# The query feature map elu(q)+1 of the four tower layers, split over GpSimd and VectorE, and an activation table preload on ScalarE

A Trainium2 kernel in raw Bass, reviewed for correctness before it was run.

## The reference

~~~python
import numpy as np
import jax
import jax.numpy as jnp
def _softmax(x, axis=-1):
    return jax.nn.softmax(x, axis=axis)
def _gelu(x):
    return jax.nn.gelu(x, approximate=True)
def _silu(x):
    return jax.nn.silu(x)
def _sigmoid(x):
    return jax.nn.sigmoid(x)
def _layernorm(x, axis=-1, eps=1e-05):
    m = jnp.mean(x, axis=axis, keepdims=True)
    v = jnp.var(x, axis=axis, keepdims=True)
    return (x - m) / jnp.sqrt(v + eps)
def _scatter_add(tgt, idx, src, axis=0):
    return tgt.at[idx].add(src)
def _segment_sum(src, seg, n):
    return jax.ops.segment_sum(src, seg, n)
kernel_name = 'mk_lm_tower_d1_tok_ids512_r4_524c9d'
def setup_inputs(seed: int=0):
    np.random.seed(seed)
    _w = jnp.asarray
    def _rec_inputs():
        import jax
        import jax.numpy as jnp
        _rk = jax.random.key(seed)
        x = jax.random.randint(jax.random.fold_in(_rk, 1), (128, 128), 0, 31999, jnp.int32)
        return x
    x = _rec_inputs()
    def _L0_tok_setup():
        import jax, jax.numpy as jnp
        import numpy as np
        D_MODEL = 128
        HEADS = 8
        DFF = 512
        LAYERS = 4
        VOCAB = 8000
        MAX_LEN = 1024
        BATCH = 4
        SEQ = 1024
        EPS_LN = 0.001
        EPS_ATTN = 1e-06
        def positional_encoding(length, depth):
            half = depth // 2
            positions = np.arange(length)[:, None]
            depths = np.arange(half)[None, :] / half
            angle_rads = positions * (1.0 / 10000.0 ** depths)
            pe = np.concatenate([np.sin(angle_rads), np.cos(angle_rads)], axis=-1)
            return jnp.asarray(pe, dtype=jnp.float32)
        def _layer_norm(x, g, b):
            m = jnp.mean(x, axis=-1, keepdims=True)
            v = jnp.mean(jnp.square(x - m), axis=-1, keepdims=True)
            return (x - m) * jax.lax.rsqrt(v + EPS_LN) * g + b
        def _encoder_forward(tokens, emb, pos_enc, Wq, bq, Wk, bk, Wv, bv, Wo, bo, ln1_g, ln1_b, W1, b1, W2, b2, ln2_g, ln2_b):
            B, S = tokens.shape
            x = emb[tokens] * jnp.sqrt(jnp.float32(D_MODEL)) + pos_enc[None, :S, :]
            for i in range(LAYERS):
                q = jax.nn.elu((x @ Wq[i] + bq[i]).reshape(B, S, HEADS, -1)) + 1.0
                k = jax.nn.elu((x @ Wk[i] + bk[i]).reshape(B, S, HEADS, -1)) + 1.0
                v = (x @ Wv[i] + bv[i]).reshape(B, S, HEADS, -1)
                key_sum = jnp.sum(k, axis=-1, keepdims=True)
                weighted = jnp.sum(k * v, axis=-1, keepdims=True)
                ctx = q * weighted / (q * key_sum + EPS_ATTN)
                attn = ctx.reshape(B, S, D_MODEL) @ Wo[i] + bo[i]
                x = _layer_norm(x + attn, ln1_g[i], ln1_b[i])
                h = jax.nn.relu(x @ W1[i] + b1[i]) @ W2[i] + b2[i]
                x = _layer_norm(x + h, ln2_g[i], ln2_b[i])
            return x
        key = jax.random.key(seed)
        ks = jax.random.split(key, 8)
        s = 0.02
        L, d = (LAYERS, D_MODEL)
        w = lambda k, shape: jax.random.normal(k, shape, jnp.float32) * s
        return {'tokens': jax.random.randint(ks[0], (BATCH, SEQ), 0, VOCAB), 'emb': w(ks[1], (VOCAB, d)), 'pos_enc': positional_encoding(MAX_LEN + 2, d), 'Wq': w(ks[2], (L, d, d)), 'bq': jnp.zeros((L, d), jnp.float32), 'Wk': w(ks[3], (L, d, d)), 'bk': jnp.zeros((L, d), jnp.float32), 'Wv': w(ks[4], (L, d, d)), 'bv': jnp.zeros((L, d), jnp.float32), 'Wo': w(ks[5], (L, d, d)), 'bo': jnp.zeros((L, d), jnp.float32), 'ln1_g': jnp.ones((L, d), jnp.float32), 'ln1_b': jnp.zeros((L, d), jnp.float32), 'W1': w(ks[6], (L, d, DFF)), 'b1': jnp.zeros((L, DFF), jnp.float32), 'W2': w(ks[7], (L, DFF, d)), 'b2': jnp.zeros((L, d), jnp.float32), 'ln2_g': jnp.ones((L, d), jnp.float32), 'ln2_b': jnp.zeros((L, d), jnp.float32)}
    _L0_tok_all = _L0_tok_setup()
    _L0_tok_in = {k: v for k, v in _L0_tok_all.items() if k in ('emb', 'pos_enc', 'Wq', 'bq', 'Wk', 'bk', 'Wv', 'bv', 'Wo', 'bo', 'ln1_g', 'ln1_b', 'W1', 'b1', 'W2', 'b2', 'ln2_g', 'ln2_b')}
    del _L0_tok_all
    def _L0_attn_setup():
        import jax, jax.numpy as jnp
        import numpy as np
        D = 128
        H = 4
        DK = D // 2
        DV = D
        HK = DK // H
        HV = DV // H
        GATE_LOW_RANK = 16
        GATE_LOGIT_NORMALIZER = 16.0
        LN_EPS = 1e-05
        def _gla(x, Wq, Wk, Wv, Wg, Wgk1, Wgk2, bgk2, Wo):
            B, S, _ = x.shape
            q = (x @ Wq).reshape(B, S, H, HK) * HK ** (-0.5)
            k = (x @ Wk).reshape(B, S, H, HK)
            v = (x @ Wv).reshape(B, S, H, HV)
            g = (x @ Wg).reshape(B, S, H, HV)
            gk = jax.nn.log_sigmoid(x @ Wgk1 @ Wgk2 + bgk2) / GATE_LOGIT_NORMALIZER
            gk = gk.reshape(B, S, H, HK)
            def step(h, inp):
                q_t, k_t, v_t, gk_t = inp
                h = jnp.exp(gk_t)[..., None] * h + k_t[..., None] * v_t[..., None, :]
                o_t = jnp.einsum('bhk,bhkv->bhv', q_t, h)
                return (h, o_t)
            h0 = jnp.zeros((B, H, HK, HV), x.dtype)
            xs = (q.swapaxes(0, 1), k.swapaxes(0, 1), v.swapaxes(0, 1), gk.swapaxes(0, 1))
            _, o = jax.lax.scan(step, h0, xs)
            o = o.swapaxes(0, 1)
            mu = o.mean(-1, keepdims=True)
            var = ((o - mu) ** 2).mean(-1, keepdims=True)
            o = (o - mu) * jax.lax.rsqrt(var + LN_EPS)
            o = o * jax.nn.silu(g)
            return o.reshape(B, S, DV) @ Wo
        key = jax.random.key(seed)
        ks = jax.random.split(key, 9)
        B, S = (2, 4096)
        g = lambda k, shape, scale: jax.random.normal(k, shape, dtype=jnp.float32) * scale
        return {'x': g(ks[0], (B, S, D), 1.0), 'Wq': g(ks[1], (D, DK), D ** (-0.5)), 'Wk': g(ks[2], (D, DK), D ** (-0.5)), 'Wv': g(ks[3], (D, DV), D ** (-0.5)), 'Wg': g(ks[4], (D, DV), D ** (-0.5)), 'Wgk1': g(ks[5], (D, GATE_LOW_RANK), D ** (-0.5)), 'Wgk2': g(ks[6], (GATE_LOW_RANK, DK), GATE_LOW_RANK ** (-0.5)), 'bgk2': jnp.zeros((DK,), jnp.float32), 'Wo': g(ks[7], (DV, D), DV ** (-0.5))}
    _L0_attn_all = _L0_attn_setup()
    _L0_attn_in = {k: v for k, v in _L0_attn_all.items() if k in ('Wq', 'Wk', 'Wv', 'Wg', 'Wgk1', 'Wgk2', 'bgk2', 'Wo')}
    del _L0_attn_all
    def _L0_ffn_setup():
        import jax, jax.numpy as jnp
        import numpy as np
        CAPACITY_FACTOR = 1.2
        key = jax.random.key(seed)
        k1, k2, k3 = jax.random.split(key, 3)
        B, S, D, E = (8, 1024, 128, 16)
        x = jax.random.normal(k1, (B, S, D), dtype=jnp.float32)
        switch_w = jax.random.normal(k2, (E, D), dtype=jnp.float32) * 0.02
        switch_b = jnp.zeros((E,), dtype=jnp.float32)
        expert_w = jax.random.normal(k3, (E, D, D), dtype=jnp.float32) * 0.02
        expert_b = jnp.zeros((E, D), dtype=jnp.float32)
        return {'x': x, 'switch_w': switch_w, 'switch_b': switch_b, 'expert_w': expert_w, 'expert_b': expert_b}
    _L0_ffn_all = _L0_ffn_setup()
    _L0_ffn_in = {k: v for k, v in _L0_ffn_all.items() if k in ('switch_w', 'switch_b', 'expert_w', 'expert_b')}
    del _L0_ffn_all
    return {'x': x, 'L0_tok_emb': _L0_tok_in['emb'], 'L0_tok_pos_enc': _L0_tok_in['pos_enc'], 'L0_tok_Wq': _L0_tok_in['Wq'], 'L0_tok_bq': _L0_tok_in['bq'], 'L0_tok_Wk': _L0_tok_in['Wk'], 'L0_tok_bk': _L0_tok_in['bk'], 'L0_tok_Wv': _L0_tok_in['Wv'], 'L0_tok_bv': _L0_tok_in['bv'], 'L0_tok_Wo': _L0_tok_in['Wo'], 'L0_tok_bo': _L0_tok_in['bo'], 'L0_tok_ln1_g': _L0_tok_in['ln1_g'], 'L0_tok_ln1_b': _L0_tok_in['ln1_b'], 'L0_tok_W1': _L0_tok_in['W1'], 'L0_tok_b1': _L0_tok_in['b1'], 'L0_tok_W2': _L0_tok_in['W2'], 'L0_tok_b2': _L0_tok_in['b2'], 'L0_tok_ln2_g': _L0_tok_in['ln2_g'], 'L0_tok_ln2_b': _L0_tok_in['ln2_b'], 'L0_attn_Wq': _L0_attn_in['Wq'], 'L0_attn_Wk': _L0_attn_in['Wk'], 'L0_attn_Wv': _L0_attn_in['Wv'], 'L0_attn_Wg': _L0_attn_in['Wg'], 'L0_attn_Wgk1': _L0_attn_in['Wgk1'], 'L0_attn_Wgk2': _L0_attn_in['Wgk2'], 'L0_attn_bgk2': _L0_attn_in['bgk2'], 'L0_attn_Wo': _L0_attn_in['Wo'], 'L0_ffn_switch_w': _L0_ffn_in['switch_w'], 'L0_ffn_switch_b': _L0_ffn_in['switch_b'], 'L0_ffn_expert_w': _L0_ffn_in['expert_w'], 'L0_ffn_expert_b': _L0_ffn_in['expert_b']}
def reference(x, L0_tok_emb, L0_tok_pos_enc, L0_tok_Wq, L0_tok_bq, L0_tok_Wk, L0_tok_bk, L0_tok_Wv, L0_tok_bv, L0_tok_Wo, L0_tok_bo, L0_tok_ln1_g, L0_tok_ln1_b, L0_tok_W1, L0_tok_b1, L0_tok_W2, L0_tok_b2, L0_tok_ln2_g, L0_tok_ln2_b, L0_attn_Wq, L0_attn_Wk, L0_attn_Wv, L0_attn_Wg, L0_attn_Wgk1, L0_attn_Wgk2, L0_attn_bgk2, L0_attn_Wo, L0_ffn_switch_w, L0_ffn_switch_b, L0_ffn_expert_w, L0_ffn_expert_b):
    import jax
    import jax.numpy as jnp
    def _L0_tok_ref(tokens, emb, pos_enc, Wq, bq, Wk, bk, Wv, bv, Wo, bo, ln1_g, ln1_b, W1, b1, W2, b2, ln2_g, ln2_b):
        import jax, jax.numpy as jnp
        import numpy as np
        D_MODEL = 128
        HEADS = 8
        DFF = 512
        LAYERS = 4
        VOCAB = 8000
        MAX_LEN = 1024
        BATCH = 4
        SEQ = 1024
        EPS_LN = 0.001
        EPS_ATTN = 1e-06
        def positional_encoding(length, depth):
            half = depth // 2
            positions = np.arange(length)[:, None]
            depths = np.arange(half)[None, :] / half
            angle_rads = positions * (1.0 / 10000.0 ** depths)
            pe = np.concatenate([np.sin(angle_rads), np.cos(angle_rads)], axis=-1)
            return jnp.asarray(pe, dtype=jnp.float32)
        def _layer_norm(x, g, b):
            m = jnp.mean(x, axis=-1, keepdims=True)
            v = jnp.mean(jnp.square(x - m), axis=-1, keepdims=True)
            return (x - m) * jax.lax.rsqrt(v + EPS_LN) * g + b
        def _encoder_forward(tokens, emb, pos_enc, Wq, bq, Wk, bk, Wv, bv, Wo, bo, ln1_g, ln1_b, W1, b1, W2, b2, ln2_g, ln2_b):
            B, S = tokens.shape
            x = emb[tokens] * jnp.sqrt(jnp.float32(D_MODEL)) + pos_enc[None, :S, :]
            for i in range(LAYERS):
                q = jax.nn.elu((x @ Wq[i] + bq[i]).reshape(B, S, HEADS, -1)) + 1.0
                k = jax.nn.elu((x @ Wk[i] + bk[i]).reshape(B, S, HEADS, -1)) + 1.0
                v = (x @ Wv[i] + bv[i]).reshape(B, S, HEADS, -1)
                key_sum = jnp.sum(k, axis=-1, keepdims=True)
                weighted = jnp.sum(k * v, axis=-1, keepdims=True)
                ctx = q * weighted / (q * key_sum + EPS_ATTN)
                attn = ctx.reshape(B, S, D_MODEL) @ Wo[i] + bo[i]
                x = _layer_norm(x + attn, ln1_g[i], ln1_b[i])
                h = jax.nn.relu(x @ W1[i] + b1[i]) @ W2[i] + b2[i]
                x = _layer_norm(x + h, ln2_g[i], ln2_b[i])
            return x
        return _encoder_forward(tokens, emb, pos_enc, Wq, bq, Wk, bk, Wv, bv, Wo, bo, ln1_g, ln1_b, W1, b1, W2, b2, ln2_g, ln2_b)
    def _L0_attn_ref(x, Wq, Wk, Wv, Wg, Wgk1, Wgk2, bgk2, Wo):
        import jax, jax.numpy as jnp
        import numpy as np
        D = 128
        H = 4
        DK = D // 2
        DV = D
        HK = DK // H
        HV = DV // H
        GATE_LOW_RANK = 16
        GATE_LOGIT_NORMALIZER = 16.0
        LN_EPS = 1e-05
        def _gla(x, Wq, Wk, Wv, Wg, Wgk1, Wgk2, bgk2, Wo):
            B, S, _ = x.shape
            q = (x @ Wq).reshape(B, S, H, HK) * HK ** (-0.5)
            k = (x @ Wk).reshape(B, S, H, HK)
            v = (x @ Wv).reshape(B, S, H, HV)
            g = (x @ Wg).reshape(B, S, H, HV)
            gk = jax.nn.log_sigmoid(x @ Wgk1 @ Wgk2 + bgk2) / GATE_LOGIT_NORMALIZER
            gk = gk.reshape(B, S, H, HK)
            def step(h, inp):
                q_t, k_t, v_t, gk_t = inp
                h = jnp.exp(gk_t)[..., None] * h + k_t[..., None] * v_t[..., None, :]
                o_t = jnp.einsum('bhk,bhkv->bhv', q_t, h)
                return (h, o_t)
            h0 = jnp.zeros((B, H, HK, HV), x.dtype)
            xs = (q.swapaxes(0, 1), k.swapaxes(0, 1), v.swapaxes(0, 1), gk.swapaxes(0, 1))
            _, o = jax.lax.scan(step, h0, xs)
            o = o.swapaxes(0, 1)
            mu = o.mean(-1, keepdims=True)
            var = ((o - mu) ** 2).mean(-1, keepdims=True)
            o = (o - mu) * jax.lax.rsqrt(var + LN_EPS)
            o = o * jax.nn.silu(g)
            return o.reshape(B, S, DV) @ Wo
        return _gla(x, Wq, Wk, Wv, Wg, Wgk1, Wgk2, bgk2, Wo)
    def _L0_ffn_ref(x, switch_w, switch_b, expert_w, expert_b):
        import jax, jax.numpy as jnp
        import numpy as np
        CAPACITY_FACTOR = 1.2
        B, S, D = x.shape
        E = switch_w.shape[0]
        N = B * S
        xf = x.reshape(N, D)
        logits = xf @ switch_w.T + switch_b
        probs = jax.nn.softmax(logits, axis=-1)
        route_probs = jnp.max(probs, axis=-1)
        routes = jnp.argmax(probs, axis=-1)
        oh = jax.nn.one_hot(routes, E, dtype=jnp.int32)
        pos = jnp.take_along_axis(jnp.cumsum(oh, axis=0), routes[:, None], axis=1)[:, 0] - 1
        capacity = int(CAPACITY_FACTOR * N / E)
        keep = pos < capacity
        buf = jnp.zeros((E, capacity, D), dtype=xf.dtype).at[routes, pos].set(xf)
        y = jnp.einsum('ecd,efd->ecf', buf, expert_w) + expert_b[:, None, :]
        gathered = y[routes, jnp.minimum(pos, capacity - 1)]
        out = jnp.where(keep[:, None], gathered, xf) * route_probs[:, None]
        return out.reshape(B, S, D)
    h = _L0_tok_ref(x, L0_tok_emb, L0_tok_pos_enc, L0_tok_Wq, L0_tok_bq, L0_tok_Wk, L0_tok_bk, L0_tok_Wv, L0_tok_bv, L0_tok_Wo, L0_tok_bo, L0_tok_ln1_g, L0_tok_ln1_b, L0_tok_W1, L0_tok_b1, L0_tok_W2, L0_tok_b2, L0_tok_ln2_g, L0_tok_ln2_b)
    h = h + _L0_attn_ref(_layernorm(h, axis=-1), L0_attn_Wq, L0_attn_Wk, L0_attn_Wv, L0_attn_Wg, L0_attn_Wgk1, L0_attn_Wgk2, L0_attn_bgk2, L0_attn_Wo)
    h = h + _L0_ffn_ref(_layernorm(h, axis=-1), L0_ffn_switch_w, L0_ffn_switch_b, L0_ffn_expert_w, L0_ffn_expert_b)
    return h
_drawn_inputs = setup_inputs
def setup_inputs(seed=0):
    import zlib
    import numpy as np
    out = dict(_drawn_inputs(seed))
    spreads = {'L0_tok_bq': (0.0, 2.0),
     'L0_tok_bk': (0.0, 0.8),
     'L0_tok_bv': (0.0, 0.48),
     'L0_tok_bo': (0.0, 0.1),
     'L0_tok_ln1_g': (1.0, 0.2),
     'L0_tok_ln1_b': (0.0, 0.1),
     'L0_tok_b1': (0.0, 0.1),
     'L0_tok_b2': (0.0, 0.1),
     'L0_tok_ln2_g': (1.0, 0.2),
     'L0_tok_ln2_b': (0.0, 0.1),
     'L0_attn_bgk2': (0.0, 0.305),
     'L0_ffn_switch_b': (0.0, 0.1),
     'L0_ffn_expert_b': (0.0, 0.8)}
    factors = {'L0_tok_Wq': 64.0, 'L0_tok_Wk': 6.337, 'L0_ffn_expert_w': 4.703}
    for name, (base, spread) in spreads.items():
        noise = np.random.default_rng([zlib.crc32(name.encode()), seed]).standard_normal(out[name].shape)
        drawn = base * np.exp(spread * noise) if base else spread * noise
        out[name] = jnp.asarray(drawn.astype(out[name].dtype))
    for name, factor in factors.items():
        out[name] = (out[name] * factor).astype(out[name].dtype)
    return out
~~~

## The kernel before

This version passed the check below.

Parts that the change does not touch are left out, as marked.

~~~python
from contextlib import ExitStack
import concourse.bass as bass
from concourse import mybir
F32 = mybir.dt.float32
BF16 = mybir.dt.bfloat16
I32 = mybir.dt.int32
U32 = mybir.dt.uint32
ALU = mybir.AluOpType
ACT = mybir.ActivationFunctionType
AX_X = mybir.AxisListType.X
P = 128
D = 128
LAYERS = 4
HEAD = 16
DFF = 512
FB = DFF // P
S = 128
SEQS = 4
TILE = SEQS * S
STREAMS = 2
GH = 4
GK = 16
GV = 32
HALF = S // 2
E = 16
ROW = D + 4
CHUNKS = 10
SLOTS = CHUNKS * P
FAR = 1.0e6
LAG = 4
VEC = ["bq", "bk", "bv", "bo", "ln1_g", "ln1_b", "b2", "ln2_g", "ln2_b", "b1_0", "b1_1", "b1_2", "b1_3"]
NV = len(VEC)
STAGES = ["embed"]
# ... lines 34 to 42 left out
def build(nc, tok, emb, pos, wq, wk, wv, wo, w1, w2, vec, gq, gk, gv, gg, gk1_t, gk2, gb, go, go_t, sw, sb, ew, eb, out):
    VOCAB = emb.shape[0]
    B = tok.shape[1] - STREAMS * SEQS
    N = B * S
    TILES = B // SEQS
    PAIRS = TILES // STREAMS
    CAP = int(1.2 * N / E)
    assert CAP <= SLOTS and E * SLOTS < FAR and N < FAR
    with ExitStack() as ctx:
        def sbuf(name, shape, dt=F32):
            return ctx.enter_context(nc.sbuf_tensor(name, shape, dt))
        def sem(name):
            return ctx.enter_context(nc.semaphore(name))
        slots_dram = nc.dram_tensor("slot_rows", (E * SLOTS, ROW), F32, kind="Internal").ap()
# ... lines 57 to 74 left out
        vecs = sbuf("vecs", [P, LAYERS * NV])
        zcol = sbuf("zcol", [P, 6, LAYERS])
        zb1 = sbuf("zb1", [P, LAYERS, FB])
        zmix = sbuf("zmix", [P, LAYERS])
# ... lines 79 to 117 left out
        ek = per_stream("ek", [P, TILE])
        qf = per_stream("qf", [P, TILE])
        kf = per_stream("kf", [P, TILE])
        kv = per_stream("kv", [P, TILE])
# ... lines 122 to 152 left out
        banks = [[ctx.enter_context(nc.psum_tensor(f"bank{s}{i}", [P, 512], F32)) for i in range(4)]
                 for s in range(STREAMS)]
        mn, lsp, G, dG, dX, eQ, eK, eX = eq, ek, t, u, rs, qf, kf, kv
        Q, K0, K1, V, gl, sg, gsil = cx, sq, n1, eq, ek, x, x
        load_w = sem("load_w")
# ... lines 158 to 172 left out
        s_exp = each("s_exp")
        s_min = each("s_min")
        s_elu = each("s_elu")
        s_kv = each("s_kv")
        s_sum = each("s_sum")
        s_tu = each("s_tu")
        s_rcp = each("s_rcp")
        s_cx = each("s_cx")
# ... lines 181 to 220 left out
        R_BEF = STREAMS * SEQS + 1
# ... lines 222 to 225 left out
        xin = [sbuf("xin0", [P, CHUNKS, ROW]), sbuf("xin1", [P, CHUNKS, ROW])]
        xfn = [eq[0], ek[0], qf[0], kf[0]]
        idp = [sbuf("idp0", [P, CHUNKS], U32), sbuf("idp1", [P, CHUNKS], U32)]
        yo = [sbuf("yo0", [P, CHUNKS, D]), sbuf("yo1", [P, CHUNKS, D])]
        NG_ACT = 13
        NG_DVE = 11
        NG_POOL = 2
        R_ACT = 8
        R_DVE = 19
        WLOADS = 24
        block = ctx.enter_context(nc.Block())
        PER_Y = 2 * LAYERS + 1
# ... lines 238 to 240 left out
        def wait_alone(eng, s, value):
            eng.wait_ge(s, value)
            eng.sem_inc(alone["pool" if eng.engine == nc.gpsimd.engine else "dve"], 1)
        @block.sync
        def _(sp):
# ... lines 246 to 305 left out
        def _(pe):
# ... lines 307 to 310 left out
            for l in range(LAYERS):
                v = vecs[:, l * NV:(l + 1) * NV]
                if l > 0:
                    beta = vecs[:, (l - 1) * NV + VEC.index("ln2_b"):(l - 1) * NV + VEC.index("ln2_b") + 1]
                else:
                    beta = zero_col[:]
                for i, w in enumerate((wqs, wks, wvs)):
# ... lines 318 to 338 left out
            def qkv(it, s, l):
                if l == 0:
                    pe.wait_ge(x0[s], it + 1)
                else:
                    pe.wait_ge(s_y[s], it * PER_Y + 2 * l)
                for i, w in enumerate((wqs, wks, wvs)):
# ... lines 345 to 423 left out
                    .then_inc(r_cnt[s], 1)
            with pe.Fori(0, PAIRS) as it:
                for s, name in stage_order():
                    if name == "embed":
                        embed(it, s)
                    elif name == "centre":
                        centre_(it, s)
                    elif name == "cvar":
                        var(it, s, 2 * LAYERS, 2)
                    elif name == "gates":
                        gates(it, s)
                    elif name == "values":
                        values(it, s)
                    elif name == "scores":
                        scores(it, s)
                    elif name == "outs":
                        outs(it, s)
                    elif name == "ovar":
                        ovar(it, s)
                    elif name == "project":
                        project(it, s)
                    elif name == "route":
                        route(it, s)
                    elif name[0] == "qkv":
                        qkv(it, s, name[1])
                    elif name[0] == "sums":
                        sums(it, s, name[1])
                    elif name[0] == "mix":
                        mix(it, s, name[1])
                    elif name[0] == "var1":
                        var(it, s, 2 * name[1], 2)
                    elif name[0] == "up":
                        up(it, s, name[1])
                    elif name[0] == "down":
                        down(it, s, name[1])
                    elif name[0] == "var2":
                        var(it, s, 2 * name[1] + 1, 1)
            def expert_chunk(e, c, cc):
                pe.wait_ge(f_xf, e * CHUNKS + c + 1)
                pe.transpose(ftr[cc % 4][:, 0:P], xfn[cc % 4][:, 0:P], ident[:]).then_inc(f_tr, 1)
            def expert_product(e, c, cc):
                pe.wait_ge(f_xT, e * CHUNKS + c + 1)
                pe.wait_ge(f_o, e * CHUNKS + c + 1)
                o = fyb[cc % 4][:, 0:P]
                pe.matmul(o, xfT[cc % 4][:, 0:P], ews[:, bass.ds(e, 1), :].rearrange("p a d -> p (a d)"),
                          start=True, stop=False)
                pe.matmul(o, ones_r[:], ebs[0:1, bass.ds(e, 1), :].rearrange("p a d -> p (a d)"),
                          start=False, stop=True).then_inc(f_y, 1)
            with pe.Fori(0, E // 2) as e2:
                for i in range(2 * CHUNKS + 1):
                    if i < 2 * CHUNKS:
                        expert_chunk(e2 * 2 + i // CHUNKS, i % CHUNKS, i)
                    if i >= 1:
                        expert_product(e2 * 2 + (i - 1) // CHUNKS, (i - 1) % CHUNKS, i - 1)
        @block.scalar
        def _(act):
            act.wait_ge(ready, 1)
            def qkv(it, s, l):
                act.wait_ge(s_qkv[s], it * (3 * LAYERS) + 3 * l + 1)
                act.activation(eq[s][:], banks[s][0][:], ACT.Exp, bias=zcol[:, 0, l:l + 1]).then_inc(s_exp[s], 1)
                act.wait_ge(s_qkv[s], it * (3 * LAYERS) + 3 * l + 2)
                act.activation(ek[s][:], banks[s][1][:], ACT.Exp, bias=zcol[:, 2, l:l + 1]).then_inc(s_exp[s], 1)
            def sums(it, s, l):
                act.wait_ge(s_tu[s], it * (2 * LAYERS) + 2 * l + 1)
                act.activation(t[s][:], t[s][:], ACT.Ln, bias=eps_attn[:]).then_inc(s_rcp[s], 1)
                act.wait_ge(s_rcp[s], it * (2 * LAYERS) + 2 * l + 1)
                act.activation(t[s][:], t[s][:], ACT.Exp, scale=-1.0).then_inc(s_rcp[s], 1)
            def square(it, s, n, b, shift):
                act.wait_ge(s_z[s], it * PER_Y + n + 1)
                act.activation(sq[s][:], banks[s][b][:], ACT.Square, bias=shift).then_inc(s_sq[s], 1)
            def deviation(it, s, n, b, eps):
                act.wait_ge(s_var[s], it * PER_Y + n + 1)
                act.activation(rs[s][:], banks[s][b][:], ACT.Ln, bias=eps[:]).then_inc(s_rs[s], 1)
                act.wait_ge(s_rs[s], it * (2 * PER_Y) + 2 * n + 1)
                act.activation(rs[s][:], rs[s][:], ACT.Exp, scale=-0.5).then_inc(s_rs[s], 1)
            def gates(it, s):
                act.wait_ge(g_proj[s], it * 5 + 1)
                act.activation(lsp[s][:], banks[s][0][:], ACT.Abs, bias=gbs[:]).then_inc(g_act[s], 1)
                act.wait_ge(g_act[s], it * NG_ACT + 1)
                act.activation(lsp[s][:], lsp[s][:], ACT.Exp, scale=-1.0).then_inc(g_act[s], 1)
                act.wait_ge(g_act[s], it * NG_ACT + 2)
                act.activation(lsp[s][:], lsp[s][:], ACT.Ln, bias=one_c[:]).then_inc(g_act[s], 1)
                act.wait_ge(g_dve[s], it * NG_DVE + 2)
                act.activation(hid[s][:, 1, :], hid[s][:, 2, :], ACT.Exp, scale=-1.0).then_inc(g_act[s], 1)
                act.wait_ge(g_act[s], it * NG_ACT + 4)
                act.activation(hid[s][:, 1, :], hid[s][:, 1, :], ACT.Ln, bias=one_c[:]).then_inc(g_act[s], 1)
                act.wait_ge(g_act[s], it * NG_ACT + 5)
                act.activation(hid[s][:, 1, :], hid[s][:, 1, :], ACT.Exp, scale=-1.0).then_inc(g_act[s], 1)
            def values(it, s):
                act.wait_ge(g_proj[s], it * 5 + 5)
                act.wait_ge(g_dve[s], it * NG_DVE + 3)
                act.activation(V[s][:], banks[s][0][:], ACT.Copy).then_inc(g_act[s], 1)
            def decay(it, s):
                act.wait_ge(g_dve[s], it * NG_DVE + 5)
                act.activation(eQ[s][:], dG[s][:], ACT.Exp, scale=1.0 / 16).then_inc(g_act[s], 1)
                act.activation(eK[s][:], dG[s][:], ACT.Exp, scale=-1.0 / 16).then_inc(g_act[s], 1)
                act.wait_ge(g_dve[s], it * NG_DVE + 6)
                act.activation(eX[s][:, 0:SEQS * HALF], dX[s][:, 0:SEQS * HALF], ACT.Exp, scale=1.0 / 16) \
                    .then_inc(g_act[s], 1)
            def outs(it, s):
                act.wait_ge(g_o[s], it * 2 + 1)
                act.activation(sq[s][:], banks[s][0][:], ACT.Square).then_inc(g_act[s], 1)
            def ovar(it, s):
                act.wait_ge(g_o[s], it * 2 + 2)
                act.activation(rs[s][:], banks[s][1][:], ACT.Ln, bias=eps_norm[:]).then_inc(g_act[s], 1)
                act.wait_ge(g_act[s], it * NG_ACT + 12)
                act.activation(rs[s][:], rs[s][:], ACT.Exp, scale=-0.5).then_inc(g_act[s], 1)
            def project(it, s):
                act.wait_ge(g_h2[s], it + 1)
                act.wait_ge(row_free[s], it + 1)
                act.activation(row[s][:, :, 0:D], banks[s][2][:].rearrange("p (q d) -> p q d", q=SEQS), ACT.Copy) \
                    .then_inc(r_act[s], 1)
            def stats(it, s):
# ... lines 537 to 590 left out
        def _(dve):
# ... lines 592 to 597 left out
            for l in range(LAYERS):
                beta = col(l - 1, "ln2_b") if l else zero_col[:]
                dve.tensor_tensor(work[:, l, 0:1], col(l, "bo"), beta, ALU.add)
                last = dve.tensor_tensor(work[:, l, 1:2], col(l, "b2"), col(l, "ln1_b"), ALU.add)
            last.then_inc(prep_dve, 1)
            k = 0
# ... lines 604 to 613 left out
            for w, i in wm:
                last = dve.tensor_reduce(wmean[:, i:i + 1], w, AX_X, ALU.add)
            last.then_inc(prep_v, 1)
            dve.wait_ge(prep_v, 1)
            dve.tensor_scalar(wmean[:, 0:k - GH], wmean[:, 0:k - GH], 1.0 / D, None, ALU.mult)
            dve.tensor_scalar(wmean[:, k - GH:k], wmean[:, k - GH:k], 1.0 / GV, None, ALU.mult).then_inc(prep_v, 1)
            dve.wait_ge(prep_v, 2)
            for w, i in wm:
                last = dve.tensor_scalar(w, w, wmean[:, i:i + 1], None, ALU.subtract)
            dve.wait_ge(prep_pe, 1)
            b0, b1_, b2_, b3 = banks[0]
            dve.tensor_copy(gates_w[:], b1_[:, 0:P])
            dve.tensor_copy(csw[:], b2_[:, 0:E]).then_inc(prep_dve, 1)
            for l in range(LAYERS):
                for i, name in enumerate(("bq", "bk")):
                    dve.tensor_tensor(zcol[:, 2 * i, l:l + 1], b0[:, 3 * l + i:3 * l + i + 1], col(l, name), ALU.add)
                dve.tensor_tensor(zcol[:, 4, l:l + 1], b0[:, 3 * l + 2:3 * l + 3], col(l, "bv"), ALU.add)
                for j in range(FB):
                    dve.tensor_tensor(zb1[:, l, j:j + 1], b0[:, 32 + FB * l + j:33 + FB * l + j], col(l, f"b1_{j}"),
                                      ALU.add)
            dve.tensor_copy(zmix[:], b0[:, 16:16 + LAYERS])
            dve.tensor_copy(zdown[:], b0[:, 20:20 + LAYERS])
            dve.tensor_copy(zcen[:], b0[:, 24:25]).then_inc(prep_v, 1)
            dve.wait_ge(prep_v, 3)
            for i in range(2):
                dve.tensor_scalar(zcol[:, 2 * i + 1, :], zcol[:, 2 * i, :], 1.0, None, ALU.add)
            for l in range(LAYERS):
                if l:
                    g = col(l - 1, "ln2_g")
                    for w in (wqs, wks, wvs):
                        dve.tensor_scalar(w[:, l, :], w[:, l, :], g, None, ALU.mult)
                    dve.tensor_scalar(res1[:, l, :], centre[:], g, None, ALU.mult)
                else:
                    dve.tensor_copy(res1[:, l, :], centre[:])
                g = col(l, "ln1_g")
                dve.tensor_scalar(w1s[:, l, :], w1s[:, l, :], g, None, ALU.mult)
                dve.tensor_scalar(res2[:, l, :], centre[:], g, None, ALU.mult)
            dve.tensor_scalar(res3[:], centre[:], col(LAYERS - 1, "ln2_g"), None, ALU.mult)
            dve.memset(before[:, 0, :], 0.0)
            dve.wait_ge(prep_pe, 2)
            dve.tensor_copy(gocsw[:], b3[:, 0:E]).then_inc(prep_v, 1)
            dve.wait_ge(prep_v, 4)
            def token_rows(it, s):
                n = it * 3
                dve.wait_ge(ids_in[s], it * 16 + 16)
                dve.tensor_scalar(idf[s][:], ids[s][:], 0.0, float(VOCAB), ALU.is_lt, ALU.mult).then_inc(idx_step[s], 1)
                dve.tensor_copy(idn[s][:], ids[s][:]).then_inc(idx_step[s], 1)
                dve.wait_ge(idx_step[s], n + 2)
                dve.tensor_tensor(idf[s][:], idf[s][:], idn[s][:], ALU.add).then_inc(idx_step[s], 1)
                dve.wait_ge(idx_step[s], n + 3)
                dve.tensor_scalar(idx[s][:], idf[s][:], 0.0, float(VOCAB - 1), ALU.max, ALU.min) \
                    .then_inc(idx_done[s], 1)
            for s in range(STREAMS):
                token_rows(0, s)
            dve.memset(void_col[:], 0.0).then_inc(ready, 1)
            def embed(it, s):
                dve.wait_ge(embT[s], it + 1)
                dve.scalar_tensor_tensor(out=x[s][:].rearrange("p (q t) -> p q t", q=SEQS),
                                         in0=banks[s][0][:].rearrange("p (q t) -> p q t", q=SEQS), scalar=D ** 0.5,
                                         in1=posT[:].unsqueeze(1).to_broadcast([P, SEQS, S]),
                                         op0=ALU.mult, op1=ALU.add).then_inc(x0[s], 1)
            def qkv(it, s, l):
                for i, (e, f, b) in enumerate(((eq, qf, 0), (ek, kf, 1))):
                    dve.wait_ge(s_min[s], it * (2 * LAYERS) + 2 * l + i + 1)
                    dve.scalar_tensor_tensor(out=f[s][:], in0=banks[s][b][:], scalar=zcol[:, 2 * i + 1, l:l + 1],
                                             in1=e[s][:], op0=ALU.add, op1=ALU.max).then_inc(s_elu[s], 1)
                dve.wait_ge(s_qkv[s], it * (3 * LAYERS) + 3 * l + 3)
                dve.wait_ge(s_elu[s], it * (2 * LAYERS) + 2 * l + 2)
                dve.scalar_tensor_tensor(out=kv[s][:], in0=banks[s][2][:], scalar=zcol[:, 4, l:l + 1], in1=kf[s][:],
                                         op0=ALU.add, op1=ALU.mult).then_inc(s_kv[s], 1)
            def sums(it, s, l):
                dve.wait_ge(s_sum[s], it * (2 * LAYERS) + 2 * l + 1)
                dve.tensor_tensor(t[s][:], banks[s][3][:], qf[s][:], ALU.mult).then_inc(s_tu[s], 1)
                dve.wait_ge(s_sum[s], it * (2 * LAYERS) + 2 * l + 2)
                dve.tensor_tensor(u[s][:], banks[s][1][:], qf[s][:], ALU.mult).then_inc(s_tu[s], 1)
            def normed(it, s, n, b, shift, dst):
                dve.wait_ge(s_rs[s], it * (2 * PER_Y) + 2 * n + 2)
                dve.scalar_tensor_tensor(out=dst, in0=banks[s][b][:], scalar=shift, in1=rs[s][:],
                                         op0=ALU.add, op1=ALU.mult).then_inc(s_y[s], 1)
            def up(it, s, l):
                for j, b in enumerate((3, 1, 2, 0)):
                    dve.wait_ge(s_h[s], it * (FB * LAYERS) + FB * l + j + 1)
                    dve.tensor_scalar(hid[s][:, j, :], banks[s][b][:], zb1[:, l, j:j + 1], 0.0, ALU.add, ALU.max) \
                        .then_inc(s_relu[s], 1)
            def gates(it, s):
                dve.wait_ge(g_proj[s], it * 5 + 1)
                dve.wait_ge(g_act[s], it * NG_ACT + 1)
                dve.tensor_scalar(mn[s][:], banks[s][0][:], gbs[:], 0.0, ALU.add, ALU.min).then_inc(g_dve[s], 1)
                dve.wait_ge(g_proj[s], it * 5 + 4)
                dve.tensor_scalar(hid[s][:, 2, :], banks[s][3][:], -40.0, None, ALU.max).then_inc(g_dve[s], 1)
                dve.wait_ge(g_act[s], it * NG_ACT + 3)
                dve.wait_ge(g_dve[s], it * NG_DVE + 1)
                dve.tensor_tensor(lsp[s][:], mn[s][:], lsp[s][:], ALU.subtract).then_inc(g_dve[s], 1)
                dve.wait_ge(g_dve[s], it * NG_DVE + 3)
                dve.tensor_tensor_scan(G[s][:], restart[:].rearrange("p q t -> p (q t)"), lsp[s][:], 0.0,
                                       ALU.mult, ALU.add).then_inc(g_dve[s], 1)
            def decay(it, s):
                dve.wait_ge(g_dve[s], it * NG_DVE + 4)
                g4 = G[s][:].rearrange("p (q f t) -> p q f t", q=SEQS, f=2)
                mids = g4[:, :, :, HALF // 2 - 1:HALF // 2]
                dve.tensor_tensor(dG[s][:].rearrange("p (a t) -> p a t", t=HALF),
                                  G[s][:].rearrange("p (a t) -> p a t", t=HALF),
                                  G[s][:].rearrange("p (a t) -> p a t", t=HALF)[:, :, HALF // 2 - 1:HALF // 2]
                                  .to_broadcast([P, 2 * SEQS, HALF]), ALU.subtract).then_inc(g_dve[s], 1)
                dve.tensor_tensor(dX[s][:, 0:SEQS * HALF].rearrange("p (q t) -> p q t", q=SEQS),
                                  mids[:, :, 1, :].to_broadcast([P, SEQS, HALF]), g4[:, :, 0, :], ALU.subtract) \
                    .then_inc(g_dve[s], 1)
                dve.wait_ge(g_proj[s], it * 5 + 2)
                dve.wait_ge(g_act[s], it * NG_ACT + 8)
                dve.scalar_tensor_tensor(out=Q[s][:], in0=banks[s][1][:], scalar=GK ** -0.5, in1=eQ[s][:],
                                         op0=ALU.mult, op1=ALU.mult).then_inc(g_dve[s], 1)
                dve.wait_ge(g_proj[s], it * 5 + 3)
                dve.wait_ge(g_act[s], it * NG_ACT + 9)
                dve.tensor_tensor(K0[s][:], banks[s][2][:], eK[s][:], ALU.mult).then_inc(g_dve[s], 1)
                dve.wait_ge(g_act[s], it * NG_ACT + 10)
                k4 = banks[s][2][:].rearrange("p (q f t) -> p q f t", q=SEQS, f=2)
                dve.tensor_tensor(K1[s][:].rearrange("p (q f t) -> p q f t", q=SEQS, f=2)[:, :, 0, :], k4[:, :, 0, :],
                                  eX[s][:, 0:SEQS * HALF].rearrange("p (q t) -> p q t", q=SEQS), ALU.mult) \
                    .then_inc(g_dve[s], 1)
                dve.wait_ge(g_act[s], it * NG_ACT + 6)
                dve.wait_ge(g_hT[s], it + 1)
                dve.tensor_tensor(gsil[s][:], banks[s][3][:], hid[s][:, 1, :], ALU.mult).then_inc(g_dve[s], 1)
            def scores(it, s):
                dve.wait_ge(g_score[s], it * GH + 1)
                for h in range(GH):
                    dve.wait_ge(g_score[s], it * GH + h + 1)
                    dve.tensor_tensor(hid[s][:, h, :].rearrange("p (q t) -> p q t", q=SEQS),
                                      banks[s][h][:].rearrange("p (q t) -> p q t", q=SEQS),
                                      causal[:].unsqueeze(1).to_broadcast([P, SEQS, S]), ALU.mult) \
                        .then_inc(g_mask[s], 1)
            def ovar(it, s):
# ... lines 745 to 758 left out
            def stats(it, s):
# ... lines 760 to 763 left out
                dve.wait_ge(r_dve[s], n + 3)
                dve.tensor_tensor(lg[s][:], lg[s][:], sbs[:].unsqueeze(1).to_broadcast([P, SEQS, E]), ALU.add) \
                    .then_inc(r_dve[s], 1)
                dve.wait_ge(r_dve[s], n + 4)
# ... lines 768 to 778 left out
            def route(it, s):
                n = it * R_DVE
                dve.wait_ge(r_act[s], it * R_ACT + 4)
                dve.tensor_reduce(sm[s][:], ex[s][:], AX_X, ALU.add).then_inc(r_dve[s], 1)
                dve.wait_ge(r_dve[s], n + 12)
                dve.reciprocal(row[s][:, :, D + 2], sm[s][:]).then_inc(r_dve[s], 1)
# ... lines 785 to 787 left out
                dve.wait_ge(r_dve[s], n + 14)
                dve.tensor_scalar(sc2[s][:], sc1[s][:], 1.0, None, ALU.add).then_inc(r_dve[s], 1)
                dve.scalar_tensor_tensor(out=sc3[s][:], in0=sc1[s][:], scalar=-1.0, in1=mv[s][:, :, 0],
                                         op0=ALU.mult, op1=ALU.mult).then_inc(r_dve[s], 1)
                dve.tensor_scalar(row[s][:, :, D + 3], token_no[:], tile_start[s][:], None, ALU.add) \
                    .then_inc(r_dve[s], 1)
                dve.wait_ge(r_dve[s], n + 18)
                dve.tensor_scalar(tile_start[s][:], tile_start[s][:], float(STREAMS * TILE), None, ALU.add) \
                    .then_inc(r_dve[s], 1)
                dve.wait_ge(r_cnt[s], it + 1)
                o = s * SEQS
                for q in range(SEQS):
                    dve.tensor_tensor(before[:, o + q + 1, :], before[:, o + q, :],
                                      banks[s][1][:, (SEQS + q) * E:(SEQS + q + 1) * E], ALU.add) \
                        .then_inc(r_before, 1)
                    dve.wait_ge(r_before, it * (R_BEF) + o + q + 1)
            def slots(it, s):
                m = it * 7
                cnt = banks[s][1][:, 0:SEQS * E].rearrange("p (q e) -> p q e", q=SEQS)
                dve.tensor_tensor(pick[s][:], cnt, before[:, s * SEQS:(s + 1) * SEQS, :], ALU.add) \
                    .then_inc(r_slot[s], 1)
                dve.wait_ge(r_slot[s], m + 1)
# ... lines 810 to 813 left out
                dve.wait_ge(r_slot[s], m + 2)
                dve.tensor_reduce(place[s][:], pick[s][:], AX_X, ALU.add).then_inc(r_slot[s], 1)
                dve.tensor_scalar(slot_f[s][:], m2[s][:], -float(SLOTS), float(E * SLOTS - 1), ALU.mult, ALU.add) \
                    .then_inc(r_slot[s], 1)
                dve.wait_ge(r_slot[s], m + 4)
                dve.tensor_scalar(over[s][:], place[s][:], float(CAP), FAR, ALU.is_gt, ALU.mult).then_inc(r_slot[s], 1)
                dve.tensor_tensor(slot_f[s][:], slot_f[s][:], place[s][:], ALU.add).then_inc(r_slot[s], 1)
                dve.wait_ge(r_slot[s], m + 6)
                dve.tensor_tensor(slot[s][:], slot_f[s][:], over[s][:], ALU.add).then_inc(r_slot[s], 1)
            with dve.Fori(0, PAIRS) as it:
                for s, name in stage_order():
# ... lines 825 to 868 left out
            def finish_chunk(e2, i):
                b, c = i // CHUNKS, i % CHUNKS
                dve.wait_ge(f_y, e2 * (2 * CHUNKS) + i + 1)
                dve.scalar_tensor_tensor(out=yo[b][:, c, :], in0=fyb[i % 4][:, 0:D], scalar=xin[b][:, c, D + 2:D + 3],
                                         in1=xin[b][:, c, 0:D], op0=ALU.mult, op1=ALU.add).then_inc(f_o, 1)
            with dve.Fori(0, E // 2) as e2:
                for i in range(2 * CHUNKS + 3):
                    if i < 2 * CHUNKS:
                        norm_chunk(e2, i)
                    if i >= 3:
                        finish_chunk(e2, i - 3)
        @block.gpsimd
        def _(pool):
            for a in (gqs, gks, gk2s, gbs):
                pool.memset(a[:], 0.0)
            pool.memset(void_row[:], FAR)
            pool.memset(onesf[:], 1.0).then_inc(const2, 1)
            for a, v in ((ident, 0.0), (mean_all, 1.0 / D), (ones_b, 1.0), (ones_r, 1.0),
                         (eps_attn, 1e-6), (eps_tower, 1e-3), (eps_norm, 1e-5), (one_c, 1.0), (restart, 1.0),
                         (tile_start[0], 0.0), (tile_start[1], float(TILE))):
                last = pool.memset(a[:], v)
            last.then_inc(pool_step, 1)
            pool.wait_ge(pool_step, 1)
            pool.memset(restart[:, :, 0:1], 0.0)
            pool.affine_select(out=ident[:], in_=ident[:], compare_op=ALU.not_equal, fill=1.0, base=0,
                               pattern=[[-1, P]], channel_multiplier=1).then_inc(pool_step, 1)
            pool.affine_select(out=causal[:], in_=onesf[:], compare_op=ALU.is_ge, fill=0.0, base=0,
                               pattern=[[1, P]], channel_multiplier=-1).then_inc(pool_step, 1)
            for m, w in ((head_sum, HEAD), (mean_v, GV)):
                pool.affine_select(out=m[:].rearrange("p (g c) -> p g c", c=w),
                                   in_=onesf[:].rearrange("p (g c) -> p g c", c=w), compare_op=ALU.is_ge, fill=0.0,
                                   base=0, pattern=[[-w, P // w], [0, w]], channel_multiplier=1).then_inc(pool_step, 1)
            pool.wait_ge(pool_step, 5)
            for m, w in ((head_sum, HEAD), (mean_v, GV)):
                pool.affine_select(out=m[:].rearrange("p (g c) -> p g c", c=w),
                                   in_=m[:].rearrange("p (g c) -> p g c", c=w), compare_op=ALU.is_ge, fill=0.0,
                                   base=w - 1, pattern=[[w, P // w], [0, w]], channel_multiplier=-1) \
                    .then_inc(pool_step, 1)
            pool.tensor_copy(tri[:], causal[:]).then_inc(const, 1)
            pool.iota(rank_i[:], [[0, SEQS], [-1, E]], base=E, channel_multiplier=0).then_inc(pool_step, 1)
            pool.iota(token_i[:], [[S, SEQS]], base=0, channel_multiplier=1).then_inc(pool_step, 1)
            pool.wait_ge(pool_step, 9)
            pool.tensor_scalar(mean_v[:], mean_v[:], 1.0 / GV, None, ALU.mult).then_inc(const, 1)
            pool.tensor_copy(rank[:], rank_i[:])
            pool.tensor_copy(token_no[:], token_i[:]).then_inc(const, 1)
            pool.tensor_tensor(centre[:], ident[:], mean_all[:], ALU.subtract).then_inc(const, 1)
            def gather(it, s):
                wait_alone(pool, idx_done[s], it + 1)
                for q in range(SEQS):
                    pool.indirect_dma_start(rows[s][:, q, :], None, emb, bass.IndirectOffsetOnAxis(
                        ap=idx[s][:, q:q + 1], axis=0), bounds_check=VOCAB - 1, oob_is_err=False) \
                        .then_inc(rows_in[s], 16)
            for s in range(STREAMS):
                gather(0, s)
                pool.sem_inc(row_free[s], 1)
                pool.sem_inc(plain_free[s], 1)
            for b in range(2):
                pool.sem_inc(f_free[b], 1)
            pool.sem_inc(f_o, 4)
            pool.wait_ge(void_out, 16 * E)
            pool.wait_ge(ready, 1)
            def qkv(it, s, l):
                for i, e in enumerate((eq, ek)):
                    wait_alone(pool, s_exp[s], it * (2 * LAYERS) + 2 * l + i + 1)
                    pool.tensor_scalar(e[s][:], e[s][:], 1.0, None, ALU.min).then_inc(s_min[s], 1)
            def sums(it, s, l):
                pool.wait_ge(s_rcp[s], it * (2 * LAYERS) + 2 * l + 2)
                pool.wait_ge(s_tu[s], it * (2 * LAYERS) + 2 * l + 2)
                pool.tensor_tensor(cx[s][:], u[s][:], t[s][:], ALU.mult).then_inc(s_cx[s], 1)
            def centre_(it, s):
                i = (LAYERS - 1) * NV
                g, b = i + VEC.index("ln2_g"), i + VEC.index("ln2_b")
                wait_alone(pool, s_y[s], it * PER_Y + 2 * LAYERS)
                pool.tensor_scalar(hT[s][:], x[s][:], vecs[:, g:g + 1], vecs[:, b:b + 1], ALU.mult, ALU.add) \
                    .then_inc(g_hT[s], 1)
            def decay(it, s):
                wait_alone(pool, g_dve[s], it * NG_DVE + 8)
                k = [a[s][:].rearrange("p (q f t) -> p q f t", q=SEQS, f=2)[:, :, 1, :] for a in (K1, K0)]
                pool.tensor_copy(k[0], k[1]).then_inc(g_pool[s], 1)
            def ovar(it, s):
                pool.wait_ge(g_dve[s], it * NG_DVE + 11)
                pool.tensor_tensor(cx[s][:], u[s][:], gsil[s][:], ALU.mult).then_inc(g_pool[s], 1)
            def scatter(it, s):
                pool.wait_ge(r_slot[s], it * 7 + 7)
                wait_alone(pool, r_dve[s], it * R_DVE + 19)
                for q in range(SEQS):
                    pool.indirect_dma_start(slots_dram, bass.IndirectOffsetOnAxis(ap=slot[s][:, q:q + 1], axis=0),
                                            row[s][:, q, :], None, bounds_check=E * SLOTS - 1, oob_is_err=False) \
                        .then_inc(row_out[s], 16)
            with pool.Fori(0, PAIRS) as it:
                for s, name in stage_order():
                    if name == ("up", 0):
                        pool.wait_ge(embT[s], it + 1)
                        gather(it + 1, s)
                    elif name == "centre":
                        centre_(it, s)
                    elif name == "decay":
                        decay(it, s)
                    elif name == "ovar":
                        ovar(it, s)
                    elif name == "slots":
                        scatter(it, s)
                    elif name[0] == "qkv":
                        qkv(it, s, name[1])
                    elif name[0] == "sums":
                        sums(it, s, name[1])
            for s in range(STREAMS):
                pool.wait_ge(rows_in[s], 16 * SEQS * (PAIRS + 1))
                pool.wait_ge(plain_out[s], 16 * PAIRS)
            with pool.Fori(0, E // 2) as e2:
                for b in range(2):
                    for c in range(CHUNKS):
                        wait_alone(pool, f_o, e2 * (2 * CHUNKS) + b * CHUNKS + c + 5)
                        pool.indirect_dma_start(out, bass.IndirectOffsetOnAxis(ap=idp[b][:, c:c + 1], axis=0),
                                                yo[b][:, c, :], None, bounds_check=N - 1, oob_is_err=False) \
                            .then_inc(f_out[b], 16)
_VECS = {"bq": "L0_tok_bq", "bk": "L0_tok_bk", "bv": "L0_tok_bv", "bo": "L0_tok_bo", "ln1_g": "L0_tok_ln1_g",
         "ln1_b": "L0_tok_ln1_b", "b2": "L0_tok_b2", "ln2_g": "L0_tok_ln2_g", "ln2_b": "L0_tok_ln2_b"}
def kernel(**inputs):
    import numpy as np
    import concourse.bacc as bacc
# ... lines 990 to 993 left out
    for l in range(LAYERS):
        for name in VEC:
            if name in _VECS:
                columns.append(a[_VECS[name]][l])
            else:
                j = int(name[-1])
                columns.append(a["L0_tok_b1"][l, j * P:(j + 1) * P])
# ... lines 1001 to 1015 left out
    for name, v in ins:
        v = np.ascontiguousarray(v)
        arrays[f"in_{name}"] = v
        args.append(nc.dram_tensor(f"in_{name}", v.shape, mybir.dt.from_np(v.dtype), kind="ExternalInput").ap())
    b = a["x"].shape[0]
    args.append(nc.dram_tensor("out_rows", (b * S, D), F32, kind="ExternalOutput").ap())
# ... lines 1022 to 1025 left out
~~~

## The change

The query path now holds elu(z) itself and adds the 1 only where q multiplies the key sum and the weighted sum, so that q is formed in the reference's order, with its fp32 rounding near zero. GpSimd produces min(exp(z), 1) - 1. VectorE takes its maximum with z and then uses (qf + 1) * sum in one fused instruction each for `t` and `u`. The key path keeps its form with the 1 already added. ScalarE loads the table set that holds both Exp and Ln before its first wait.

~~~diff
--- before.py
+++ after.py
@@ -476,8 +476,9 @@
                     if i >= 1:
                         expert_product(e2 * 2 + (i - 1) // CHUNKS, (i - 1) % CHUNKS, i - 1)
         @block.scalar
         def _(act):
+            act.preload_act_table_set("natural_log_exp_and_others")
             act.wait_ge(ready, 1)
             def qkv(it, s, l):
                 act.wait_ge(s_qkv[s], it * (3 * LAYERS) + 3 * l + 1)
                 act.activation(eq[s][:], banks[s][0][:], ACT.Exp, bias=zcol[:, 0, l:l + 1]).then_inc(s_exp[s], 1)
@@ -674,19 +675,21 @@
                                          op0=ALU.mult, op1=ALU.add).then_inc(x0[s], 1)
             def qkv(it, s, l):
                 for i, (e, f, b) in enumerate(((eq, qf, 0), (ek, kf, 1))):
                     dve.wait_ge(s_min[s], it * (2 * LAYERS) + 2 * l + i + 1)
-                    dve.scalar_tensor_tensor(out=f[s][:], in0=banks[s][b][:], scalar=zcol[:, 2 * i + 1, l:l + 1],
+                    dve.scalar_tensor_tensor(out=f[s][:], in0=banks[s][b][:], scalar=zcol[:, 3 * i, l:l + 1],
                                              in1=e[s][:], op0=ALU.add, op1=ALU.max).then_inc(s_elu[s], 1)
                 dve.wait_ge(s_qkv[s], it * (3 * LAYERS) + 3 * l + 3)
                 dve.wait_ge(s_elu[s], it * (2 * LAYERS) + 2 * l + 2)
                 dve.scalar_tensor_tensor(out=kv[s][:], in0=banks[s][2][:], scalar=zcol[:, 4, l:l + 1], in1=kf[s][:],
                                          op0=ALU.add, op1=ALU.mult).then_inc(s_kv[s], 1)
             def sums(it, s, l):
                 dve.wait_ge(s_sum[s], it * (2 * LAYERS) + 2 * l + 1)
-                dve.tensor_tensor(t[s][:], banks[s][3][:], qf[s][:], ALU.mult).then_inc(s_tu[s], 1)
+                dve.scalar_tensor_tensor(out=t[s][:], in0=qf[s][:], scalar=1.0, in1=banks[s][3][:],
+                                         op0=ALU.add, op1=ALU.mult).then_inc(s_tu[s], 1)
                 dve.wait_ge(s_sum[s], it * (2 * LAYERS) + 2 * l + 2)
-                dve.tensor_tensor(u[s][:], banks[s][1][:], qf[s][:], ALU.mult).then_inc(s_tu[s], 1)
+                dve.scalar_tensor_tensor(out=u[s][:], in0=qf[s][:], scalar=1.0, in1=banks[s][1][:],
+                                         op0=ALU.add, op1=ALU.mult).then_inc(s_tu[s], 1)
             def normed(it, s, n, b, shift, dst):
                 dve.wait_ge(s_rs[s], it * (2 * PER_Y) + 2 * n + 2)
                 dve.scalar_tensor_tensor(out=dst, in0=banks[s][b][:], scalar=shift, in1=rs[s][:],
                                          op0=ALU.add, op1=ALU.mult).then_inc(s_y[s], 1)
@@ -929,9 +932,12 @@
             pool.wait_ge(ready, 1)
             def qkv(it, s, l):
                 for i, e in enumerate((eq, ek)):
                     wait_alone(pool, s_exp[s], it * (2 * LAYERS) + 2 * l + i + 1)
-                    pool.tensor_scalar(e[s][:], e[s][:], 1.0, None, ALU.min).then_inc(s_min[s], 1)
+                    if i == 0:
+                        pool.tensor_scalar(e[s][:], e[s][:], 1.0, -1.0, ALU.min, ALU.add).then_inc(s_min[s], 1)
+                    else:
+                        pool.tensor_scalar(e[s][:], e[s][:], 1.0, None, ALU.min).then_inc(s_min[s], 1)
             def sums(it, s, l):
                 pool.wait_ge(s_rcp[s], it * (2 * LAYERS) + 2 * l + 2)
                 pool.wait_ge(s_tu[s], it * (2 * LAYERS) + 2 * l + 2)
                 pool.tensor_tensor(cx[s][:], u[s][:], t[s][:], ALU.mult).then_inc(s_cx[s], 1)
~~~

## The check

The check is the build for the chip, then a run in the instruction-level simulator with its race detector on. The run must end, and the outputs must be finite and agree with the reference within bounds. The ways it can end:

A. it passes
B. a data race: two accesses to the same memory (SBUF, PSUM or DRAM) that nothing orders, a PSUM bank conflict among them
C. a semaphore race: a wait that different increments can meet, or an increment or clear that is not ordered with a wait and can change what the wait sees
D. deadlock or hang: instructions wait on each other for ever, whether the build finds the cycle, the simulator stops, or the run times out
E. NaN or inf turns up in an output or on the way
F. wrong values: finite, but they differ from the reference by more than the check allows
G. a read of memory that was never written or still holds another tile's data, or an access out of bounds
H. the build refuses the kernel: no space, an operand or instruction that the hardware rules do not allow, or a check of the builder such as low-precision accumulation
I. the chip stops the program with an error

## The review, before the run

**Algebra of the query path.** GpSimd now writes `eq = min(exp(z), 1) - 1`. VectorE writes `qf = max(bank0 + zcol[:, 0], eq)`.
- For z > 0 this is max(z, 0) = z.
- For z <= 0 it is max(z, exp(z) - 1) = exp(z) - 1.
- So qf = elu(z), and `(qf + 1) * bank` restores q in both `t` and `u`.

**Column index.** `zcol[:, 3 * i, l:l + 1]` gives column 0 for q (bias without the 1) and column 3 for k. Column 3 is what the old `2 * i + 1` gave for i = 1. The k branch on GpSimd still has a lone `ALU.min`, so kf = elu + 1 as before. Column 1 is still written but no longer read in `qkv`, which is harmless.

**Order of zcol.** Column 0 is written in the preparation loop before the `prep_v` increment that `dve.wait_ge(prep_v, 3)` awaits. Column 3 is written after that wait and before `prep_v` reaches 4. Both waits precede the main loop. ScalarE also reads column 0, which is read against read.

**Other readers of qf and eq.** In the code shown, tower qf is read only by the two products in `sums`. The key sums come from kf and kv. The aliases `eQ = qf`, `mn = eq`, `V = eq` and `xfn` are rewritten by their own stages before use, so the changed meaning does not reach them. PE's `sums` body is left out, but q has no place in a key sum.

**Semaphore counts.** Each arm of the new `if i == 0` increments `s_min` once. That is 2 per layer and 8 per trip, matching `it * (2 * LAYERS) + 2 * l + i + 1`. `s_tu` still rises by 2 per layer, in the same order. No wait moved, and each replaced instruction touches the same tiles and banks as before, so the orders that held for `t`, `u`, `qf` and banks 1 and 3 still hold.

**Operands.** The new fused products take qf from SBUF and one bank from PSUM. The Trainium skill (PSUM — Partial Sum Buffer) allows one PSUM tensor input per VectorE instruction. With one SBUF tensor input, the two-quadrant hang does not arise. GpSimd touches only SBUF. A two-op `tensor_scalar` on GpSimd already exists in `centre_`.

**Numerics.**
- Near -1 the fp32 spacing is 2^-24, about 6e-8, so q is rounded to that grid. The reference's elu followed by + 1.0 rounds the same way, so very negative z gives q = 0 in both.
- With eps 1e-6 in the denominator this matters, and it moves towards the reference.
- qf >= -1 because exp >= 0, so t >= 0 and Ln sees at least 1e-6. At q = 0, u = 0 and cx = 0 * 1e6 = 0, with no NaN.
- The exp is still clamped by min before the -1.
- A bf16 qf would ruin this. However, `sbuf` defaults to F32, no dtype is passed for qf, and qf also serves as the expert transpose input.

**Table preload.** `act.preload_act_table_set("natural_log_exp_and_others")` runs before any activation and touches no tile or semaphore. The Trainium skill (ScalarE: Activation LUTs) names this set as holding exp and ln, with cheap functions present in every set. It also says the back end inserts a load wherever an activation needs one. Abs, Square and Copy are therefore not at risk.

**Least trust.** The preload call deserves the least trust. No other line uses it, so its name and string argument cannot be confirmed from the code. If the builder rejects it, the build fails. Second is the dtype of qf, whose helper is left out.

Chances: A 85%, B 1%, C 1%, D 1%, E 1%, F 3%, G 1%, H 6%, I 1%.

Forecast: A

## The result

The version passed the check.

## Which parts matter

Each of these was run through the same check:

- the change without its part at lines 480 to 480 (from `act.wait_ge(ready, 1)`) of the kernel before: passed the check
- the change without its part at lines 686 to 688 (from `dve.tensor_tensor(t[s][:], banks[s][3][:], qf[s][:], ALU.mult).then_in`) of the kernel before: produced NaN or inf ("NonfiniteError: dt.float32@t0_set:[[512, 128], [1, 512]]_acted has 31920 nan elements, 48.7060546875%")
- the change without its part at lines 933 to 933 (from `pool.tensor_scalar(e[s][:], e[s][:], 1.0, None, ALU.min).then_inc(s_mi`) of the kernel before: gave wrong values ("output 0 (128, 128, 128): relative error 3.854e-02 (under 2e-2 is asked for); farthest at (95, 2, 71): 0.11945300549268723 for 1.2925894260406494")

## Why

**The query value stays whole across three engines.** GpSimd writes `pool.tensor_scalar(e[s][:], e[s][:], 1.0, -1.0, ALU.min, ALU.add)` for `eq`. VectorE takes the maximum with bank 0 plus `zcol[:, 3 * i, l:l + 1]`, which for i = 0 is column 0, the bias without the 1. So `qf` is z for z > 0 and exp(z) - 1 otherwise. The fused products put the 1 back through `scalar=1.0` with `op0=ALU.add, op1=ALU.mult`.

**The sign of `t` keeps Ln legal.** ScalarE runs `act.activation(t[s][:], t[s][:], ACT.Ln, bias=eps_attn[:])`. The exponential is never negative, so `qf` is at least -1, `(qf + 1)` is at least 0, the key sum of `kf` is not negative either, and Ln sees about 1e-6 or more.

The run without the two fused products decides this place. There `t` is a key sum times elu(z), which is negative wherever z is. The tool then reports NaN in 31920 elements of `t0_set`, 48.7% of 128 x 512, which fits about half of z being negative.

**The -1.0 on GpSimd and the later +1 belong together.** Without the GpSimd part, `qf` is max(z, min(exp(z), 1)), and adding 1 gives 1 + exp(z) for negative z. Everything is finite, and the run gave a relative error of 3.854e-02 against 2e-2.

The damage is limited because `q * weighted / (q * key_sum + EPS_ATTN)` hardly depends on q while `q * key_sum` is far above 1e-6. It falls mainly where exp(z) is tiny: the reference's context value there is near zero, while the broken form gives almost the full weighted sum over the key sum. The factor 64 on `L0_tok_Wq` makes such z common.

**The rounding is the reference's.** Storing exp(z) - 1 in fp32 rounds near -1 to steps of 2^-24, and the later +1 is exact there. The reference's elu followed by `+ 1.0` does the same. At q = 0, `u` is 0 and the quotient is 0.

**Order did not move.** Each arm of `if i == 0` increments `s_min` once, so a layer still gives 2 and a trip 8, as `it * (2 * LAYERS) + 2 * l + i + 1` expects. `s_tu` still rises twice per layer. The replaced instructions keep the tiles and banks they had. An arm without its increment would leave VectorE waiting on `s_min` (not run).

**The preload is not needed for the pass.** The change without it passed too. That agrees with the Trainium skill (ScalarE: Activation LUTs), which says the back end places a load before every activation that needs one.

**What the evidence leaves open.** The change of column in `zcol` was not run alone. With column 1 kept, `qf + 1` would be z + 2 for z above about -1.84 and right below. The value is wrong only where q is above about 0.16, far above the epsilon, so the quotient would move little and the check might not notice; that is inference, not run. The runs also print no error for either whole version, so they do not show that the new form is closer to the reference than the old, which passed as well.

## On a chip

The simulator pass gives no time on a chip, so any gain from the preload is open. By the Trainium skill (ScalarE: Activation LUTs), ScalarE's Exp is a table fit, measured up to 165 ULP off on trn2 for inputs in [1,2); whether the simulator reproduces that error is shown by nothing above.

## The review in hindsight

The forecast was right. The deciding step was to work out `qf` = elu(z) on both sides of zero and then to note "qf >= -1 because exp >= 0, so t >= 0 and Ln sees at least 1e-6". The run without the fused products fails exactly there, with NaN in `t`.

The review traced the three changed pieces of the query path as one identity, and the runs without the GpSimd part and without the fused products show that each of these two needs the other. Its column check, `3 * i` giving 0 and 3, is sound and was not tested by a run of its own.

It placed least trust in the preload call. The build accepted the call, and the version without it passed as well, so the real hazard of this change lay in the split of the +1 rather than there. That ranking was fair given that no other printed line uses the call.

## What to carry to other kernels

When a constant is moved from one engine's instruction to another's, write the value of each intermediate tile on every branch and check that all pieces of the move are present; here two different pieces left out gave NaN in one case and wrong values in the other. When an intermediate can now be negative, follow it to the next Ln and find the line that makes it non-negative again. Where a factor almost cancels in a quotient, look at the region where the epsilon counts, because errors elsewhere may stay small.
